# A change to a kernel

A Trainium2 kernel in raw Bass. Each change is traced through the code before it is run; then its result is given, and at the end why.

## The inputs

The reference program's inputs, by name, type and shape:

~~~text
L0_attn_resid: float32 [4, 1024, 1024]
L0_attn_Wq: float32 [1024, 1024]
L0_attn_Wk: float32 [1024, 256]
L0_attn_Wv: float32 [1024, 256]
L0_attn_Wo: float32 [1024, 1024]
L0_ffn_lora_A: float32 [8, 16, 1024]
L0_ffn_lora_B: float32 [8, 1024, 16]
L0_ffn_W: float32 [1024, 1024]
L0_ffn_bias: float32 [1024]
L0_ffn_lora_weights: float32 [8]
L0_c: float32 [4, 1024]
L0_wmod: float32 [1024, 6144]
~~~

## The kernel

This version passes the check below. Parts that the changes do not touch are left out, as marked.

~~~python
from contextlib import ExitStack
import concourse.bass as bass
from concourse import mybir
from concourse.alu_op_type import AluOpType as ALU
import math
import numpy as np
F32 = mybir.dt.float32
F32R = mybir.dt.float32r
BF16 = mybir.dt.bfloat16
ACT = mybir.ActivationFunctionType
AX = mybir.AxisListType
P = 128
B, T, D = 4, 1024, 1024
H, KV, DH = 32, 8, 32
G = H // KV
DC = D // P
TT = T // P
HALF = 512
NMOD = 6
NLORA, RANK = 8, 16
LORA_SCALE = 2.0
EPS = 1e-5
SM_SCALE = 1.0 / math.sqrt(DH)
MASKED = -1e30
MHI, MLO = 3 * DH, 3 * DH + 1
KS = MLO + 1
CHUNKS = [("k", 0), ("k", 1), ("v", 0), ("v", 1)] + [("q", g) for g in range(KV)]
NC = len(CHUNKS)
HB = 2 * B
NG = B * KV
ROPED = [c for c in range(NC) if CHUNKS[c][0] != "v"]
NRP = len(ROPED)
XB = 4
STAGES = 2
PPS, TPS, QF, QST = 3, 2, 2, 3
TURN_V = {3: 0, 4: 1}
TURN_H = {5: (0, 1), 6: (2, 3), 7: (4, 5), 8: (6, 7)}
HEADS_Q, HEADS_K = 2, 4
EXP_UNITS = []
for _hf in range(2):
    for _j in range(4 * _hf + 4):
        _lo = max(HALF * _hf, P * _j)
        _n = HALF * (_hf + 1) - _lo
        for _hs in ([(0, 1), (2, 3)] if _n > 256 else [(0, 1, 2, 3)]):
            EXP_UNITS.append((_hf, _j, _hs, _lo, _n))
NE = len(EXP_UNITS)
DIAGONAL = [u for u in range(NE) if EXP_UNITS[u][3] == P * EXP_UNITS[u][1]]
ND = len(DIAGONAL)
RING_UNITS = [u for u in range(NE) if EXP_UNITS[u][1] > 0]
NR = len(RING_UNITS)
TAIL_FROM = {0: 4, 1: 7}
QUADS = [[u for u in range(NE) if EXP_UNITS[u][:2] == k] for k in sorted(set(e[:2] for e in EXP_UNITS))]
NQ = len(QUADS)
QUAD_OF = {u: q for q in range(NQ) for u in QUADS[q]}
FIRST_OF = [min(u for u in range(NE) if EXP_UNITS[u][0] == hf) for hf in range(2)]
LAST_OF = [max(u for u in range(NE) if EXP_UNITS[u][0] == hf) for hf in range(2)]
FIRST_QUAD, LAST_QUAD = [QUAD_OF[u] for u in FIRST_OF], [3, NQ - 1]
TAIL = [[u for u in RING_UNITS if EXP_UNITS[u][0] == hf and EXP_UNITS[u][1] >= TAIL_FROM[hf]] for hf in range(2)]
POOL_ADDS = [u for u in RING_UNITS if u not in TAIL[0] + TAIL[1]]
NP = len(POOL_ADDS)
POOL_DONE = [sum(EXP_UNITS[u][0] <= hf for u in POOL_ADDS) for hf in range(2)]
MAX_UNITS = []
for _i in range(TT):
    _n = P * (_i + 1)
    for _lo in range(0, _n, HALF):
        _w = min(HALF, _n - _lo)
        _per = HALF // _w if _w in (P, 2 * P) else 1
        for _h in range(0, G, _per):
            MAX_UNITS.append((_i, _lo, _w, tuple(range(_h, _h + _per)), _lo + _w == _n))
NM = len(MAX_UNITS)
LARGE = 3.4028234e38
WIDE = [i for i in range(TT) if P * (i + 1) > HALF]
RING = 12
BATCH = 2
QS = 3
SS, MS = 2, 3
LAG = 2
SUM_AT = {1: 6, 0: 12}
AHEAD = 5
TURN_AT = 17
INV_AT = (9, 12, 15)
FETCH_AT, FIRST_AT, LORA_AT = (25, 2), (26, 3), (28, 13)
SCALE_AT, SPLIT_HI_AT, SPLIT_LO_AT, COEF_AT = (26, 12), (27, 10), (28, 3), (29, 10)
PARTS = [(2, 4), (3, 9), (4, 14), (5, 19)]
MOD_AT, MOD_OUT, MOD_IN = 3, 8, 13
QUARTER = D // 4
MAX_TICK = [m * NE // NM - AHEAD for m in range(NM)]
def group_steps(n):
    steps = []
    for u in range(NE):
        if n < NG:
            steps.append(("scores", n, u))
        for at, t in ((n + 1, u), (n + 2, u - NE)):
            if at < NG:
                steps += [("max", at, m) for m in range(NM) if MAX_TICK[m] == t]
        for hf in range(2):
            at = n - 1 if hf else n
            if u == SUM_AT[hf] and 0 <= at < NG:
                steps.append(("sum", at, hf))
        if n + 1 < NG and u == TURN_AT:
            steps.append(("turn", n + 1))
        if n % KV == 0 and 0 < n < NG and u in INV_AT:
            steps.append((("inv_in", "inv", "inv_out")[INV_AT.index(u)], n // KV - 1))
        for kind, at in (("fetch", FETCH_AT), ("first", FIRST_AT), ("scale", SCALE_AT), ("split_hi", SPLIT_HI_AT),
                         ("split_lo", SPLIT_LO_AT), ("lora", LORA_AT), ("coef", COEF_AT)):
            if (n, u) == at:
                steps.append((kind, 0))
        for i, (part, group) in enumerate(PARTS):
            if n == group and u in (MOD_AT, MOD_OUT, MOD_IN):
                steps.append(({MOD_AT: "mod", MOD_OUT: "mod_out", MOD_IN: "mod_in"}[u], i))
        at, v = (n, u - LAG) if u >= LAG else (n - 1, u - LAG + NE)
        if 0 <= at < NG and v == QUADS[QUAD_OF[v]][-1] and QUAD_OF[v] % BATCH == BATCH - 1:
            steps += [("values", at, q) for q in range(QUAD_OF[v] - BATCH + 1, QUAD_OF[v] + 1)]
    return steps
STEPS = [s for n in range(NG + 1) for s in group_steps(n)]
FIRST_MAXIMA = [(0, m) for m in range(NM)] + [(1, m) for m in range(NM) if MAX_TICK[m] < 0]
UNIT_AT = {}
for _c in range(1, NC):
    for _k in (range(1, DC - 1) if _c in (3, 4) else range(1, DC, 2)):
        if len(UNIT_AT) < len(FIRST_MAXIMA):
            UNIT_AT[len(UNIT_AT)] = (_c, _k)
assert len(UNIT_AT) == len(FIRST_MAXIMA)
TURN_FIRST = NM + 2
SMALL = [s for s in STEPS if s[0] in ("max", "turn", "sum", "mod")]
BANK = {s: i % MS for i, s in enumerate(SMALL)}
BEFORE = {s: SMALL[i - MS] if i >= MS else None for i, s in enumerate(SMALL)}
class Signal:
    def __init__(self, nc, ctx, name, per, step=1, start=0):
        self.sem, self.per, self.step, self.start = ctx.enter_context(nc.semaphore(name)), per, step, start
    def at(self, rnd, k):
        rnd, later = rnd if isinstance(rnd, tuple) else (rnd, 0)
        return rnd * (self.per * self.step) + (k + later * self.per) * self.step + self.start
class Count:
    def __init__(self, nc, ctx, name, step=1):
        self.sem, self.step = ctx.enter_context(nc.semaphore(name)), step
    def at(self, k):
        return k * self.step
class Early:
    def __init__(self, nc, ctx):
        def sb(name, shape, dt=F32):
            return ctx.enter_context(nc.sbuf_tensor(name, shape, dt))
        self.w_hi = sb("w_hi", [P, NC, DC, P], F32R)
        self.xt = [sb(f"x_in{i}", [P, D]) for i in range(XB)]
        with ExitStack() as before:
            self.wm0 = before.enter_context(nc.sbuf_tensor("wm0", [P, DC // 2, 4, HALF], F32))
        self.h0 = [sb("h_hi0", [P, DC, HALF], F32R), sb("h_lo0", [P, DC, HALF], F32R)]
        self.raw = [sb(f"w_raw{i}", [P, DC, P]) for i in range(STAGES)]
        self.hf = [sb(f"h_raw{i}", [P, HALF]) for i in range(TPS)]
class Shared:
    def __init__(self, nc, ctx):
        def sb(name, shape, dt=F32):
            return ctx.enter_context(nc.sbuf_tensor(name, shape, dt))
        q0, self.V, q1 = sb("q_stack0", [P, G, T], F32R), sb("v", [P, 2, TT, KV * DH]), sb("q_stack1", [P, G, T], F32R)
        self.qs, self.ks = [q0, q1], [sb(f"k_stack{i}", [P, T], F32R) for i in range(2)]
        self.maskS = sb("mask_q_k", [P, 2, G, P], BF16)[:, 0, :, :]
        self.identr = sb("ident_b", [P, 2, P], BF16)[:, 0, :]
        self.mhl = sb("neg_max_hilo", [P, P], F32R)[:, :]
        self.mrow = sb("neg_max_rows", [2 * G * TT, P], F32R)[:, :]
        self.negm = sb("neg_max", [P, 2, G, TT])[:, :, :, :]
        self.mfull = sb("neg_max_and_hi", [P, G * TT, 2])[:, :, :]
        def count(name, step=1):
            return Count(nc, ctx, name, step)
        self.s_st = [count(f"stack_loaded{i}", 16 * 6) for i in range(QS)]
        self.s_v = [count(f"v_loaded{i}", 16) for i in range(2)]
        self.s_p1, self.s_mx, self.s_mc, self.s_mh, self.s_ml, self.s_mt, self.s_me = (count(n) for n in (
            "max_scores", "max_taken", "max_joined", "max_hi", "max_lo", "max_turned", "max_rows"))
        self.s_mr = [count(f"max_stacked{i}", 32) for i in range(QS)]
        self.s_qs = [count(f"qk_stored{i}", 16) for i in range(QST)]
        self.s_vs = count("v_stored", 16)
        self.init = count("max_init")
def fetch_stack(sp, sh, qs, ks, qk_in, n):
    b, g, s = n // KV, n % KV, n % QS
    for row, part in enumerate((0, 0, 1)):
        sp.dma_start(qs[DH * row:DH * row + DH, :, :].bitcast(F32),
                     qk_in[b, HEADS_Q + g, part].rearrange("(h d) t -> d h t", d=DH)).then_inc(sh.s_st[s].sem, 16)
    for row, part in enumerate((0, 1, 0)):
        k = DH * (g % HEADS_K)
        sp.dma_start(ks[DH * row:DH * row + DH, :].bitcast(F32),
                     qk_in[b, g // HEADS_K, part, k:k + DH, :]).then_inc(sh.s_st[s].sem, 16)
def fetch_v(sp, sh, v_in, b):
    sp.dma_start(sh.V[:, b % 2, :, :], v_in[b].rearrange("(i p) d -> p i d", p=P)).then_inc(sh.s_v[b % 2].sem, 16)
def stack_rows(sp, sh, qs, n):
    sp.wait_ge(sh.s_me.sem, sh.s_me.at(n + 1))
    for i in range(2):
        sp.dma_start(qs[MHI + i:MHI + i + 1, :, :].rearrange("a h (i n) -> a (h i) n", n=P).bitcast(F32),
                     sh.mrow[G * TT * i:G * TT * (i + 1), :].bitcast(F32)).then_inc(sh.s_mr[n % QS].sem, 16)
def max_product(nc, sh, qs, ks, bank, m):
    i, lo, w, hs, diag = MAX_UNITS[m]
    dst = bank[:, 0:len(hs) * w].rearrange("p (h n) -> p h n", h=len(hs))
    first = diag and w == P
    if first:
        nc.tensor.matmul(dst[:, :, :], sh.identr, sh.maskS[:, 0:len(hs), :], start=True, stop=False)
    for a, h in enumerate(hs):
        last = nc.tensor.matmul(dst[:, a, :], qs[0:MHI, h, i * P:(i + 1) * P], ks[0:MHI, lo:lo + w],
                                start=not first and (a == 0 or not diag), stop=not diag or first and a == len(hs) - 1)
    if diag and not first:
        last = nc.tensor.matmul(dst[:, :, w - P:w], sh.identr, sh.maskS[:, 0:len(hs), :], start=False, stop=True)
    last.then_inc(sh.s_p1.sem, 1)
def max_reduce(nc, dve, sh, bank, n, m):
    i, lo, w, hs, diag = MAX_UNITS[m]
    dve.wait_ge(sh.s_p1.sem, sh.s_p1.at(NM * n + m + 1))
    if m == 0 and n:
        dve.wait_ge(sh.s_ml.sem, sh.s_ml.at(n))
    src = bank[:, 0:len(hs) * w].rearrange("p (h n) -> p h n", h=len(hs))
    nc.vector.tensor_reduce(sh.negm[:, lo // HALF, hs[0]:hs[-1] + 1, i:i + 1], src, AX.X, ALU.max,
                            negate=True).then_inc(sh.s_mx.sem, 1)
def max_split(nc, dve, sh, n):
    both = sh.negm.rearrange("p s h i -> p (h i) s")
    dve.wait_ge(sh.s_mx.sem, sh.s_mx.at(NM * (n + 1)))
    nc.vector.tensor_reduce(sh.mfull[:, :, 0:1], both, AX.X, ALU.min).then_inc(sh.s_mc.sem, 1)
    nc.vector.tensor_reduce(sh.mfull[:, :, 1:2].bitcast(F32R), both, AX.X, ALU.min, negate=True).then_inc(sh.s_mc.sem, 1)
    if n:
        dve.wait_ge(sh.s_mt.sem, sh.s_mt.at(n))
    nc.vector.tensor_reduce(sh.mhl[:, 0:G * TT].rearrange("p (c o) -> p c o", o=1), both, AX.X, ALU.min
                            ).then_inc(sh.s_mh.sem, 1)
    dve.wait_ge(sh.s_mc.sem, sh.s_mc.at(2 * n + 2))
    with nc.allow_low_precision(reason="the low half: two terms, rounded once"):
        nc.vector.tensor_reduce(sh.mhl[:, G * TT:2 * G * TT].rearrange("p (c o) -> p c o", o=1), sh.mfull, AX.X, ALU.add
                                ).then_inc(sh.s_ml.sem, 1)
def qkv(nc, early, sh, consts, x_in, wq_in, wk_in, wv_in, c_in, wmod_in, silu_cols, mod_cols, rope_in, qk_out, v_out):
    x_t = x_in.rearrange("b (t p) d -> (b t) p d", p=P)
    with ExitStack() as ctx:
        def sb(name, shape, dt=F32):
            return ctx.enter_context(nc.sbuf_tensor(name, shape, dt))
        with ExitStack() as before:
            wm1 = before.enter_context(nc.sbuf_tensor("wm1", [P, DC // 2, 4, HALF], F32))
        h1 = [sb("h_hi1", [P, DC, HALF], F32R)[:, :, :], sb("h_lo1", [P, DC, HALF], F32R)[:, :, :]]
        h = [[t[:, :, :] for t in early.h0], h1]
        w_lo_rows = sb("w_lo", [P, NC, DC, P], F32R)
        w = [[t[:, c, :, :] for c in range(NC)] for t in (early.w_hi, w_lo_rows)]
        wm = [(early.wm0, wm1)[k // 4][:, k % 4, :, :] for k in range(DC)]
        qst = [sb(f"roped_hilo{i}", [P, 2, HALF], F32R) for i in range(QST)]
        vst = sb("v_rows", [P, 4, P])
        crow, erow, srow = (qst[i][0:B, :, :].rearrange("p a n -> p (a n)").bitcast(F32) for i in range(3))
        mrows = vst[:, :, :].rearrange("p i d -> p (i d)")
        qf = [sb(f"proj_raw{i}", [P, HALF]) for i in range(QF)]
        qc, rot = sb("proj_cos", [P, HALF]), sb("proj_rot", [P, HALF])
        xt = early.xt
        rope = sb("rope", [P, 2, T])
        hf = early.hf
        stats, mv, sd = sb("stats", [P, 4, 12]), sb("mean_var", [P, 4, 2]), sb("std", [P, 4, 4])
        ident = consts[:, 0:P]
        raw = [t[:, :, :] for t in early.raw]
        pps = [ctx.enter_context(nc.psum_tensor(f"proj_ps{i}", [P, HALF], F32)) for i in range(PPS)]
        tps = [ctx.enter_context(nc.psum_tensor(f"turn_ps{i}", [P, HALF], F32)) for i in range(TPS)]
        vps = ctx.enter_context(nc.psum_tensor("v_ps", [P, HALF], F32))
        mps = ctx.enter_context(nc.psum_tensor("mod_ps", [P, HALF], F32))
        ups = ctx.enter_context(nc.psum_tensor("mod_turned", [P, HALF], F32))
        max_banks = [mps, ups] + tps
        def count(name, step=1):
            return Count(nc, ctx, name, step)
        s_x = [count(f"x_loaded{i}", 16) for i in range(XB)]
        s_raw = [count(f"w_loaded{i}", 16) for i in range(STAGES)]
        s_rope = count("rope_loaded", 16)
        s_bn, s_ag, s_ve, s_sd, s_rs, s_nb = (count(n) for n in (
            "bn_stats", "bn_aggr", "var_eps", "std_ready", "rstd_ready", "shift_ready"))
        s_xh, s_tp, s_hs, s_hh, s_hl = (count(n) for n in (
            "x_normed", "x_turned", "h_ready", "h_hi_ready", "h_lo_ready"))
        s_wh, s_wl = count("w_hi_ready"), count("w_lo_ready")
        s_pj, s_pe = count("projected"), count("proj_taken")
        s_rc, s_sh, s_rm, s_rp, s_rh, s_rl = (count(n) for n in (
            "cos_done", "rot_ready", "sin_done", "roped", "rope_hi", "rope_lo"))
        s_vt, s_vc = count("v_turned"), count("v_taken")
        s_qs, s_vs = sh.s_qs, sh.s_vs
        s_c, s_wm = count("c_loaded", 16), [count(f"wm_loaded{k}", 16) for k in range(DC)]
        s_ce, s_c1, s_cr, s_cs, s_ct, s_cz, s_cc = (count(n) for n in (
            "c_exp_done", "c_one_added", "c_divided", "silu_rows", "silu_turned", "silu_zeroed", "silu_ready"))
        s_ma, s_mr, s_mt, s_mc = (count(n) for n in ("mod_summed", "mod_taken", "mod_rows_turned", "mod_cols_ready"))
        block = ctx.enter_context(nc.Block())
        def roped(m, c):
            return NRP * m + ROPED.index(c)
        @block.sync
        def _(sp):
            def load_x(m):
                if m:
                    sp.wait_ge(s_tp.sem, s_tp.at(DC * m))
                for t in range(4):
                    sp.dma_start(xt[t][:, :], x_t[4 * m + t]).then_inc(s_x[t].sem, 16)
            def load_w(c):
                i = c % STAGES
                if c >= STAGES:
                    sp.wait_ge(s_wl.sem, s_wl.at(c - STAGES + 1))
                kind, n = CHUNKS[c]
                src = {"q": wq_in, "k": wk_in, "v": wv_in}[kind]
                sp.dma_start(raw[i],
                             src[:, n * P:(n + 1) * P].rearrange("(k p) n -> p k n", p=P)).then_inc(s_raw[i].sem, 16)
            def store_qk(m, c):
                kind, n = CHUNKS[c]
                r = roped(m, c)
                sp.wait_ge(s_rl.sem, s_rl.at(r + 1))
                sp.dma_start(qk_out[m // 2, n if kind == "k" else HEADS_Q + n, :, :,
                                    (m % 2) * HALF:(m % 2 + 1) * HALF].rearrange("a p n -> p a n"),
                             qst[r % QST][:, :, :].bitcast(F32)).then_inc(s_qs[r % QST].sem, 16)
            def store_v(m, c):
                n = CHUNKS[c][1]
                sp.wait_ge(s_vc.sem, s_vc.at(2 * m + n + 1))
                sp.dma_start(v_out[m // 2, (m % 2) * HALF:(m % 2 + 1) * HALF, n * P:(n + 1) * P].rearrange(
                    "(i p) d -> p i d", p=P), vst[:, :, :]).then_inc(s_vs.sem, 16)
            def load_wm(k):
                sp.dma_start(wm[k], wmod_in[k * P:(k + 1) * P, 0:4 * HALF].rearrange("p (q n) -> p q n", q=4)
                             ).then_inc(s_wm[k].sem, 16)
# ... lines 302 to 338 left out
        def _(act):
            def std(m):
                act.wait_ge(s_ve.sem, s_ve.at(m + 1))
                nc.scalar.activation(sd[:, :, 1:2], sd[:, :, 0:1], ACT.Sqrt).then_inc(s_sd.sem, 1)
            def norm(m, t):
                x = xt[t]
                act.wait_ge(s_nb.sem, s_nb.at(m + 1))
                nc.scalar.activation(x[:, :], x[:, :], ACT.Identity, scale=sd[:, t, 2:3], bias=sd[:, t, 3:4]
                                     ).then_inc(s_xh.sem, 1)
            def w_hi(c):
                i = c % STAGES
                act.wait_ge(s_raw[i].sem, s_raw[i].at(c // STAGES + 1))
                nc.scalar.activation(w[0][c], raw[i], ACT.Copy
                                     ).then_inc(s_wh.sem, 1)
            def h_hi(m, k):
                act.wait_ge(s_hs.sem, s_hs.at(DC * m + k + 1))
                if m >= 2 and k == 0:
                    act.wait_ge(s_pj.sem, s_pj.at(NC * (m - 1)))
                nc.scalar.activation(h[m % 2][0][:, k, :], hf[k % TPS][:, :], ACT.Copy).then_inc(s_hh.sem, 1)
            def take(m, c):
                e = NC * m + c
                act.wait_ge(s_pj.sem, s_pj.at(e + 1))
                if e >= QF:
                    m0, c0 = (e - QF) // NC, (e - QF) % NC
                    if CHUNKS[c0][0] == "v":
                        act.wait_ge(s_vt.sem, s_vt.at(2 * m0 + CHUNKS[c0][1] + 1))
                    else:
                        act.wait_ge(s_rc.sem, s_rc.at(roped(m0, c0) + 1))
                        act.wait_ge(s_sh.sem, s_sh.at(roped(m0, c0) + 1))
                nc.scalar.copy(qf[e % QF][:, :], pps[e % PPS][:, :]).then_inc(s_pe.sem, 1)
            def take_v(m, n):
                v = 2 * m + n
                act.wait_ge(s_vt.sem, s_vt.at(v + 1))
                if v:
                    act.wait_ge(s_vs.sem, s_vs.at(v))
                nc.scalar.copy(vst[:, :, :], vps[:, :].rearrange("p (i d) -> p i d", i=4)).then_inc(s_vc.sem, 1)
            def rope_hi(m, c):
                r = roped(m, c)
                act.wait_ge(s_rp.sem, s_rp.at(r + 1))
                nc.scalar.activation(qst[r % QST][:, 0, :], qst[r % QST][:, 1, :].bitcast(F32), ACT.Copy
                                     ).then_inc(s_rh.sem, 1)
# ... lines 380 to 420 left out
            def moments(m, t):
                dve.wait_ge(s_x[t].sem, s_x[t].at(m + 1))
                if m and t == 0:
                    dve.wait_ge(s_xh.sem, s_xh.at(4 * m))
                for d in range(2):
                    last = nc.vector.bn_stats(stats[:, t, 6 * d:6 * d + 6], xt[t][:, d * HALF:(d + 1) * HALF])
                last.then_inc(s_bn.sem, 1)
                dve.wait_ge(s_bn.sem, s_bn.at(4 * m + t + 1))
                nc.vector.bn_aggr(mv[:, t, :], stats[:, t, :]).then_inc(s_ag.sem, 1)
                if t == 3:
                    dve.wait_ge(s_ag.sem, s_ag.at(4 * m + 4))
                    nc.vector.tensor_scalar(sd[:, :, 0:1], mv[:, :, 1:2], EPS, None, ALU.add).then_inc(s_ve.sem, 1)
            def rstd(m):
                dve.wait_ge(s_sd.sem, s_sd.at(m + 1))
                nc.vector.reciprocal(sd[:, :, 2:3], sd[:, :, 1:2]).then_inc(s_rs.sem, 1)
                dve.wait_ge(s_rs.sem, s_rs.at(m + 1))
                nc.vector.scalar_tensor_tensor(out=sd[:, :, 3:4], in0=mv[:, :, 0:1], scalar=-1.0, in1=sd[:, :, 2:3],
                                               op0=ALU.mult, op1=ALU.mult).then_inc(s_nb.sem, 1)
            def modulate(m, k):
                n = DC * m + k
                dve.wait_ge(s_tp.sem, s_tp.at(n + 1))
                if n >= TPS:
                    dve.wait_ge(s_hl.sem, s_hl.at(n - TPS + 1))
                b = m // 2
                nc.vector.tensor_scalar(hf[n % TPS][:, :], tps[n % TPS][:, :],
                                        mod_cols[:, k, 0, b:b + 1], mod_cols[:, k, 1, b:b + 1],
                                        ALU.mult, ALU.add).then_inc(s_hs.sem, 1)
# ... lines 448 to 514 left out
            def w_lo(c):
                i = c % STAGES
                pool.wait_ge(s_wh.sem, s_wh.at(c + 1))
                nc.gpsimd.tensor_tensor(w[1][c], raw[i], w[0][c].bitcast(F32), ALU.subtract).then_inc(s_wl.sem, 1)
            def h_lo(m, k):
                pool.wait_ge(s_hh.sem, s_hh.at(DC * m + k + 1))
                nc.gpsimd.tensor_tensor(h[m % 2][1][:, k, :], hf[k % TPS][:, :], h[m % 2][0][:, k, :].bitcast(F32),
                                        ALU.subtract).then_inc(s_hl.sem, 1)
            def rope_lo(m, c):
                r = roped(m, c)
                pool.wait_ge(s_rh.sem, s_rh.at(r + 1))
                lo = qst[r % QST][:, 1, :]
                nc.gpsimd.tensor_tensor(lo, lo.bitcast(F32), qst[r % QST][:, 0, :].bitcast(F32), ALU.subtract
                                        ).then_inc(s_rl.sem, 1)
# ... lines 529 to 552 left out
            def turn_h(m, k):
                n = DC * m + k
                if k == 0:
                    pe.wait_ge(s_xh.sem, s_xh.at(4 * (m + 1)))
                if n >= TPS:
                    pe.wait_ge(s_hs.sem, s_hs.at(n - TPS + 1))
                for t in range(4):
                    last = nc.tensor.transpose(tps[n % TPS][:, t * P:(t + 1) * P],
                                               xt[t][:, k * P:(k + 1) * P], ident)
                last.then_inc(s_tp.sem, 1)
# ... lines 563 to 592 left out
            def turn_v(m, n):
                v, e = 2 * m + n, NC * m + 2 + n
                pe.wait_ge(s_pe.sem, s_pe.at(e + 1))
                if v:
                    pe.wait_ge(s_vc.sem, s_vc.at(v))
                for i in range(4):
                    last = nc.tensor.transpose(vps[:, i * P:(i + 1) * P], qf[e % QF][:, i * P:(i + 1) * P], ident)
                last.then_inc(s_vt.sem, 1)
# ... lines 601 to 627 left out
def attention(nc, sh, consts, qk_in, v_in, wmod_in, silu_cols, mod_cols, modv, pre, cs, wo_in, la_in, lb_in, lw_in, s_pre, ctx_out, sums_out, inv_t):
    with ExitStack() as ctx:
        def sb(name, shape, dt=F32):
            return ctx.enter_context(nc.sbuf_tensor(name, shape, dt))
        qs = sh.qs + [sb("q_stack2", [P, G, T], F32R)]
        ks = sh.ks + [sb("k_stack2", [P, T], F32R)]
        V = sh.V
# ... lines 635 to 645 left out
        sc = [ctx.enter_context(nc.psum_tensor(f"scores{i}", [P, 2 * HALF], F32)) for i in range(SS)]
        mp = [ctx.enter_context(nc.psum_tensor(f"scores_q{i}", [P, HALF], F32)) for i in range(MS)]
        cps = ctx.enter_context(nc.psum_tensor("ctx_ps", [P, HALF], F32))
        def count(name, step=1):
            return Count(nc, ctx, name, step)
# ... lines 651 to 662 left out
        def ring_place(g, u):
            r = NR * g + RING_UNITS.index(u)
            before = r - RING
            return r % RING, None if before < 0 else (before // NR, RING_UNITS[before % NR])
        def probs(g, u):
            hf, j, hs, lo, n = EXP_UNITS[u]
            if j == 0:
                return acc[:, g % 2, hf, hs[0]:hs[-1] + 1, :]
            v = ring[:, ring_place(g, u)[0], :]
            if n > 256:
                return v.rearrange("p (h n) -> p h n", h=2)[:, :, 0:n]
            return v[:, 0:G * n].rearrange("p (h n) -> p h n", h=G)
        def scores_of(n, u):
            w, t = EXP_UNITS[u][4], sc[(NE * n + u) % SS]
            return (t[:, :].rearrange("p (h n) -> p h n", h=2)[:, :, 0:w] if w > 256
                    else t[:, 0:G * w].rearrange("p (h n) -> p h n", h=G))
        def wait_bank(pe, step):
            before = BEFORE[step]
            if before is None:
                return
            if before[0] == "max":
                pe.wait_ge(s_mx.sem, s_mx.at(NM * before[1] + before[2] + 1))
            elif before[0] == "mod":
                pe.wait_ge(s_mo.sem, s_mo.at(before[1] + 1))
            elif before[0] == "turn":
                pe.wait_ge(s_me.sem, s_me.at(before[1] + 1))
            else:
                pe.wait_ge(s_st2.sem, s_st2.at(2 * before[1] + before[2] + 1))
        @block.sync
        def _(sp):
            def load_v(b):
                if b >= 2:
                    sp.wait_ge(s_pv.sem, s_pv.at(NQ * KV * (b - 1)))
                sp.wait_ge(sh.s_vs.sem, sh.s_vs.at(4 * (b + 1)))
                fetch_v(sp, sh, v_in, b)
            def load_stack(n):
                if n >= QS:
                    sp.wait_ge(s_p2.sem, s_p2.at(NE * (n - QS + 1)))
                if n % KV == 0:
                    for i in range(QST):
                        sp.wait_ge(sh.s_qs[i].sem, sh.s_qs[i].at(len([r for r in range(2 * (n // KV + 1) * NRP) if r % QST == i])))
                fetch_stack(sp, sh, qs[n % QS], ks[n % QS], qk_in, n)
            def store_ctx(n, hf):
                sp.wait_ge(s_ce.sem, s_ce.at(2 * n + hf + 1))
                sp.dma_start(ctx_out[n // KV, n % KV, :, hf * HALF:(hf + 1) * HALF], cf[:, hf, :]).then_inc(s_co[hf].sem, 16)
            def store_sums(n, hf):
                sp.wait_ge(s_st2.sem, s_st2.at(2 * n + hf + 1))
                sp.dma_start(sums_out[n // KV, n % KV, :, hf * HALF:(hf + 1) * HALF], cn[0:P:DH, hf, :]
                             ).then_inc(s_so[hf].sem, 16)
            def load_part(i):
                if i:
                    sp.wait_ge(s_md.sem, s_md.at(i))
                part = PARTS[i][0]
                sp.dma_start(wm, wmod_in[:, part * D:(part + 1) * D].rearrange("(k p) n -> p k n", p=P)
                             ).then_inc(s_wm.sem, 16)
            def store_part(i):
                sp.wait_ge(s_mo.sem, s_mo.at(i + 1))
                for q in range(4):
                    at = PARTS[i][0] * D + q * QUARTER
                    sp.dma_start(modv[:, at:at + QUARTER], mrow4[DH * q:DH * q + B]).then_inc(s_ms.sem, 16)
            def load_cols(i):
                part = PARTS[i][0]
                if part in (3, 4):
                    sp.wait_ge(s_ms.sem, s_ms.at(i + 1))
                    for b in range(B):
                        sp.dma_start(mod_cols[:, :, 6 - part, b:b + 1],
                                     modv[b, part * D:(part + 1) * D].rearrange("(k p a) -> p k a", p=P, a=1),
                                     allow_slow_non_contiguous=True).then_inc(s_mq.sem, 16)
            def flat(t, b):
                return t[b].rearrange("k h t -> (k h t)").rearrange("(p n) -> p n", p=P)
            def load_sums(b):
                for hf in range(2):
                    sp.wait_ge(s_so[hf].sem, s_so[hf].at(KV * (b + 1)))
                if b:
                    sp.wait_ge(s_is.sem, s_is.at(b))
                sp.dma_start(inv, flat(sums_out, b)).then_inc(s_il.sem, 16)
            def store_inv(b):
                sp.wait_ge(s_iv.sem, s_iv.at(b + 1))
                sp.dma_start(flat(inv_t, b), inv).then_inc(s_is.sem, 16)
            def fetch_weights():
                sp.wait_ge(s_md.sem, s_md.at(len(PARTS)))
                sp.dma_start(pre[:, 0:DC, :], wo_in.rearrange("(k p) n -> p k n", p=P)).then_inc(s_pre[0], 16)
            def fetch_first():
                sp.wait_ge(s_is.sem, s_is.at(B - 1))
                sp.wait_ge(s_ms.sem, s_ms.at(len(PARTS)))
                sp.dma_start(pre[:, DC, :].rearrange("p (k n) -> p k n", k=DC),
                             ctx_out[0, :, :, 0:P].rearrange("k p n -> p k n")).then_inc(s_pre[1], 16)
                for h in range(G):
                    sp.dma_start(pre[DH * h:DH * (h + 1), DC + 1, :].rearrange("p (k n) -> p k n", k=DC),
                                 inv_t[0:1, :, h, 0:P].broadcast_to([DH, KV, P])).then_inc(s_pre[1], 16)
            for step in STEPS:
                kind, n = step[0], step[1]
                if kind == "scores" and step[2] == 0:
                    if n + 2 < NG:
                        load_stack(n + 2)
                    if n == 1:
# ... lines 759 to 792 left out
            for hf in range(2):
                sp.wait_ge(s_co[hf].sem, s_co[hf].at(NG))
                sp.wait_ge(s_so[hf].sem, s_so[hf].at(NG))
        @block.scalar
        def _(act):
            def exp(n, u):
                hf, j, hs, lo, w = EXP_UNITS[u]
                if u in DIAGONAL:
                    act.wait_ge(s_dm.sem, s_dm.at(ND * n + DIAGONAL.index(u) + 1))
                else:
                    act.wait_ge(s_p2.sem, s_p2.at(NE * n + u + 1))
                if j == 0:
                    if n >= 2:
                        act.wait_ge(s_sm.sem, s_sm.at(2 * (n - 2) + hf + 1))
                else:
                    place, before = ring_place(n, u)
                    if n == 0 and place == 0 and not before:
# ... lines 810 to 812 left out
                    if before:
                        act.wait_ge(s_pv.sem, s_pv.at(NQ * before[0] + QUAD_OF[before[1]] + 1))
                        if before[1] in TAIL[0] + TAIL[1] or before[0] == NG - 1:
                            act.wait_ge(s_sm.sem, s_sm.at(2 * before[0] + EXP_UNITS[before[1]][0] + 1))
                        else:
                            act.wait_ge(s_ap.sem, s_ap.at(NP * before[0] + POOL_ADDS.index(before[1]) + 1))
                p, src = probs(n, u), scores_of(n, u)
                if w == P:
                    nc.scalar.activation(p, src, ACT.Exp, scale=SM_SCALE).then_inc(s_ex.sem, 2)
                else:
                    per = len(hs) // 2
                    for a in range(2):
                        nc.scalar.activation(p[:, a * per:(a + 1) * per, :], src[:, a * per:(a + 1) * per, :], ACT.Exp,
                                             scale=SM_SCALE).then_inc(s_ex.sem, 1)
            def take_ctx(n, hf):
                act.wait_ge(s_pv.sem, s_pv.at(NQ * n + LAST_QUAD[hf] + 1))
                if n:
                    act.wait_ge(s_co[hf].sem, s_co[hf].at(n))
                nc.scalar.copy(cf[:, hf, :], cps[:, :]).then_inc(s_ce.sem, 1)
            def take_sums(n, hf):
                act.wait_ge(s_sm.sem, s_sm.at(2 * n + hf + 1))
                if n:
                    act.wait_ge(s_so[hf].sem, s_so[hf].at(n))
                nc.scalar.copy(cn[:, hf, :], mp[BANK[("sum", n, hf)]][:, :]).then_inc(s_st2.sem, 1)
            def take_turned(n):
                act.wait_ge(s_mt.sem, s_mt.at(n + 1))
                if n:
                    before = (n - 1) % QS
                    act.wait_ge(s_mr[before].sem, s_mr[before].at((n - 1) // QS + 1))
                nc.scalar.activation(mrow, mp[BANK[("turn", n)]][0:2 * G * TT, 0:P], ACT.Copy
                                     ).then_inc(s_me.sem, 1)
            def first_hi():
                act.wait_ge(s_fc.sem, s_fc.at(1))
                nc.scalar.activation(cs[0][:, :, :], pre[:, DC, :].rearrange("p (k n) -> p k n", k=DC), ACT.Copy
                                     ).then_inc(s_fh.sem, 1)
# ... lines 848 to 865 left out
        def _(dve):
            nc.vector.memset(ones[:, :], 1.0).then_inc(init.sem, 1)
            def mask_diagonal(n, u):
                at, heads = scores_of(n, u)[:, :, 0:P], len(EXP_UNITS[u][2])
                dve.wait_ge(s_p2.sem, s_p2.at(NE * n + u + 1))
                nc.vector.tensor_tensor(at, at, consts[:, 2 * P:3 * P].rearrange("p (a n) -> p a n", a=1).broadcast_to([P, heads, P]),
                                        ALU.add).then_inc(s_dm.sem, 1)
            def mod_rows(i):
# ... lines 874 to 878 left out
                if part in (2, 5):
# ... lines 880 to 885 left out
                    nc.vector.scalar_tensor_tensor(out=mrow4, in0=high, scalar=-1.0, in1=mag,
                                                   op0=ALU.add, op1=ALU.mult).then_inc(s_mo.sem, 1)
                else:
                    nc.vector.tensor_scalar(mrow4, row, 1.0 if part == 4 else 0.0, None, ALU.add
                                            ).then_inc(s_mo.sem, 1)
            for step in STEPS:
# ... lines 892 to 904 left out
        def _(pool):
            nc.gpsimd.memset(ks[2][MHI:MHI + DH, :].bitcast(F32), 1.0).then_inc(init.sem, 1)
            def add(n, u):
                hf, j, hs, lo, w = EXP_UNITS[u]
                place = POOL_ADDS.index(u)
                same = [p for p in range(place) if EXP_UNITS[POOL_ADDS[p]][0] == hf and set(EXP_UNITS[POOL_ADDS[p]][2]) & set(hs)]
                pool.wait_ge(s_ex.sem, s_ex.at(NE * n + u + 1))
                pool.wait_ge(s_pv.sem, s_pv.at(NQ * n + FIRST_QUAD[hf] + 1))
                if same:
                    pool.wait_ge(s_ap.sem, s_ap.at(NP * n + same[-1] + 1))
                a = acc[:, n % 2, hf, hs[0]:hs[-1] + 1, lo - hf * HALF:HALF]
                nc.gpsimd.tensor_tensor(a, a, probs(n, u), ALU.add).then_inc(s_ap.sem, 1)
            def first_scale():
                pool.wait_ge(s_pre[1], 16 * (1 + G))
                nc.gpsimd.tensor_tensor(pre[:, DC, :], pre[:, DC, :], pre[:, DC + 1, :], ALU.mult).then_inc(s_fc.sem, 1)
            def first_lo():
                pool.wait_ge(s_fh.sem, s_fh.at(1))
                nc.gpsimd.tensor_tensor(cs[1][:, :, :], pre[:, DC, :].rearrange("p (k n) -> p k n", k=DC),
                                        cs[0][:, :, :].bitcast(F32), ALU.subtract).then_inc(s_pre[2], 1)
            for step in STEPS:
                if step[0] == "values" and step[1] < NG - 1:
                    for u in QUADS[step[2]]:
                        if u in POOL_ADDS:
# ... lines 928 to 933 left out
        def _(pe):
            pe.wait_ge(init.sem, 2)
            def scores(n, u):
                hf, j, hs, lo, w = EXP_UNITS[u]
                at = NE * n + u
                if u == 0:
                    pe.wait_ge(s_mr[n % QS].sem, s_mr[n % QS].at(n // QS + 1))
                per = 1 if w > 256 else HALF // w
                o = [sc[at % SS][:, a * HALF:a * HALF + per * w].rearrange("p (h n) -> p h n", h=per)
                     for a in range(len(hs) // per)]
# ... lines 944 to 950 left out
            def max_scores(n, m):
                if m == 0:
                    pe.wait_ge(s_st[n % QS].sem, s_st[n % QS].at(n // QS + 1))
                wait_bank(pe, ("max", n, m))
                max_product(nc, sh, qs[n % QS], ks[n % QS], mp[BANK[("max", n, m)]], m)
            def values(n, q):
# ... lines 957 to 969 left out
                last.then_inc(s_pv.sem, 1)
                if n == NG - 1:
                    last_sums(q)
            def last_sums(q):
                hf, j, hs, lo, w = EXP_UNITS[QUADS[q][0]]
                n, step = NG - 1, ("sum", NG - 1, hf)
                if j == 0:
                    wait_bank(pe, step)
                for u in QUADS[q]:
                    p = probs(n, u)
                    for a, h in enumerate(EXP_UNITS[u][2]):
                        last = nc.tensor.matmul(mp[BANK[step]][DH * h:DH * (h + 1), lo - hf * HALF:HALF], ones[:, :], p[:, a, :],
                                                start=(j == 0), stop=(j == 4 * hf + 3))
                if q == LAST_QUAD[hf]:
                    last.then_inc(s_sm.sem, 1)
            def turn(n):
                pe.wait_ge(s_ml.sem, s_ml.at(n + 1))
                wait_bank(pe, ("turn", n))
                nc.tensor.transpose(mp[BANK[("turn", n)]][:, 0:P], mhl.bitcast(F32), ident).then_inc(s_mt.sem, 1)
# ... lines 989 to 1001 left out
            def mod(i):
                wait_bank(pe, ("mod", i))
                pe.wait_ge(s_wm.sem, s_wm.at(i + 1))
                for k in range(DC):
                    for q in range(4):
                        last = nc.tensor.matmul(mp[BANK[("mod", i)]][DH * q:DH * (q + 1), 0:QUARTER], silu_cols[:, k, :],
                                                wm[:, k, q * QUARTER:(q + 1) * QUARTER], start=(k == 0), stop=(k == DC - 1))
                last.then_inc(s_md.sem, 1)
            for step in STEPS:
# ... lines 1011 to 1017 left out
                elif kind == "values":
                    values(n, step[2])
                elif kind == "sum" and n < NG - 1:
                    sums(n, step[2])
                elif kind == "turn":
                    turn(n)
def linear_half(nc, consts, x_in, pre, cs0, s_pre, wt_in, bias_in, modv, mod_cols, ctx_in, sums_in, inv_t, out):
    NT = B * TT
    x_t = x_in.rearrange("b (t p) d -> (b t) p d", p=P)
    out_t = out.rearrange("b (t p) d -> (b t) p d", p=P)
    XR = 4
    with ExitStack() as ctx:
        def sb(name, shape, dt=F32):
            return ctx.enter_context(nc.sbuf_tensor(name, shape, dt))
# ... lines 1032 to 1048 left out
        po = [ctx.enter_context(nc.psum_tensor(f"po{i}", [P, HALF], F32)) for i in range(2)]
        pf = [ctx.enter_context(nc.psum_tensor(f"pf{i}", [P, HALF], F32)) for i in range(2)]
        pt = [ctx.enter_context(nc.psum_tensor(f"pt{i}", [P, HALF], F32)) for i in range(2)]
        pw = [ctx.enter_context(nc.psum_tensor(f"pw{i}", [P, HALF], F32)) for i in range(2)]
        xh = xm
        def sig(name, per, step=1):
            return Signal(nc, ctx, name, per, step)
        passed_dve = ctx.enter_context(nc.semaphore("passed_dve2"))
        p_sum = ctx.enter_context(nc.semaphore("prep_sums"))
        p_wt = [ctx.enter_context(nc.semaphore(f"prep_wt{c}")) for c in range(DC)]
        p_hi, p_lo, p_lp, p_wa, p_eh, p_el, p_inv, p_put = (ctx.enter_context(nc.semaphore(n)) for n in (
# ... lines 1060 to 1075 left out
        LORA = [pf, pw, pt, pf, pw, pt, pf, pw]
        LORA_BEFORE = [None, None, None, 0, 1, 2, 3, 4]
        def steps(eng, tile, prologue):
            prologue()
            with eng.Fori(0, B - 1) as b:
                for t in range(TT):
                    tile(b * TT + t, b, t, False)
            for t in range(TT):
                tile((B - 1) * TT + t, B - 1, t, True)
        @block.sync
        def _(sp):
            def load_x(i, slot, rnd):
                sp.wait_ge(s_pre[0], 16)
                sp.dma_start(xr[slot], x_t[bass.ds(i, 1)].rearrange("a p d -> (a p) d")).then_inc(s_x[slot].sem, 16)
            def load_ctx(i, b, t, cf=cf, ri=ri):
                if not isinstance(b, int):
                    sp.wait_ge(s_pre[0], 16)
                sp.dma_start(cf, ctx_in[bass.ds(b, 1), :, :, t * P:(t + 1) * P].rearrange("a k p n -> p (a k) n")
                             ).then_inc(s_c.sem, 16)
                for h in range(G):
                    sp.dma_start(ri[DH * h:DH * (h + 1), :, :],
                                 inv_t[bass.ds(b, 1), :, h, t * P:(t + 1) * P].broadcast_to([DH, KV, P])
                                 ).then_inc(s_c.sem, 16)
            def load_ga(b):
                sp.wait_ge(s_pre[0], 16)
                sp.dma_start(ga[:, :], modv[bass.ds(b, 1), 2 * D:3 * D].broadcast_to([P, D])).then_inc(s_ga.sem, 16)
            def load_gb(b):
                sp.wait_ge(s_pre[0], 16)
                sp.dma_start(gb, modv[bass.ds(b, 1), 5 * D:6 * D].broadcast_to([P, D])).then_inc(s_gb.sem, 16)
                sp.dma_start(gbias, bias_in.rearrange("(a n) -> a n", a=1).broadcast_to([P, D])).then_inc(s_gb.sem, 16)
# ... lines 1106 to 1146 left out
            def ctx_hi(i, slot, cf=cf):
                act.wait_ge(s_cm.sem, s_cm.at(i, 1))
                nc.scalar.activation(cs[slot][0][:, :, :], cf, ACT.Copy).then_inc(s_ch.sem, 1)
            def normalize(i, slot):
                act.wait_ge(s_ve.sem, s_ve.at(i, 1))
                nc.scalar.activation(sd[:, 1:2], sd[:, 0:1], ACT.Sqrt).then_inc(s_sd.sem, 1)
                act.wait_ge(s_nb.sem, s_nb.at(i, 1))
                nc.scalar.activation(xn[:, :], xr[slot], ACT.Identity, scale=sd[:, 2:3], bias=sd[:, 3:4]
                                     ).then_inc(s_xh.sem, 1)
            def wo_hi(c):
                nc.scalar.activation(wo[0][:, c, :], pre[:, c, :], ACT.Copy).then_inc(p_hi, 1)
            def we_hi(c):
                act.wait_ge(p_wa, 2 * c + 2)
                nc.scalar.activation(we[0][:, c, :], pre[:, c, :], ACT.Copy).then_inc(p_eh, 1)
            def prologue():
                act.wait_ge(s_pre[0], 16)
                for c in range(DC):
                    wo_hi(c)
                ctx_hi(1, 1, cf1)
                for c in range(3):
                    we_hi(c)
                normalize(0, 0)
                for c in range(3, DC):
                    we_hi(c)
            def tile(i, b, t, last):
                for h in range(2):
                    act.wait_ge(s_hf.sem, s_hf.at(i, h + 1))
                    nc.scalar.activation(hs[0][:, 4 * h:4 * h + 4, :],
                                         xh[:, h * HALF:(h + 1) * HALF].rearrange("p (k n) -> p k n", k=4), ACT.Copy
                                         ).then_inc(s_hh.sem, 1)
                if not (last and t + 2 >= TT):
                    act.wait_ge(s_wo.sem, s_wo.at(i, 2))
                    ctx_hi(i + 2, t % 2)
                if not (last and t + 1 >= TT):
                    act.wait_ge(s_ht.sem, s_ht.at(i, 2))
                    normalize(i + 1, (t + 1) % XR)
            steps(act, tile, prologue)
        @block.vector
        def _(dve):
            def set_mod(b):
                nc.vector.tensor_copy(cur[:, :, :], mod_cols[:, :, 2:4, bass.ds(b, 1)].rearrange(
                    "p k c a -> p k (c a)")).then_inc(s_cur.sem, 1)
                dve.wait_ge(s_cur.sem, s_cur.at(b, 1))
# ... lines 1190 to 1212 left out
            def s_x_at(i, slot):
                return s_x[slot].at((i - slot) // XR, 1) if isinstance(i, int) else 4 * (i - slot) + 16
            def wo_lo(c):
                dve.wait_ge(p_hi, c + 1)
                nc.vector.tensor_tensor(wo[1][:, c, :], pre[:, c, :], wo[0][:, c, :].bitcast(F32), ALU.subtract
                                        ).then_inc(p_lo, 1)
            def add_lora(c):
                dve.wait_ge(p_wt[c], 16)
                for h in range(2):
                    part = pre[:, c, h * HALF:(h + 1) * HALF]
                    dve.wait_ge(p_lp, 2 * c + h + 1)
                    nc.vector.tensor_tensor(part, LORA[c][h][:, :], part, ALU.add).then_inc(p_wa, 1)
            def prologue():
                for c in range(DC):
                    wo_lo(c)
                dve.wait_ge(p_sum, 16)
                nc.vector.reciprocal(inv, inv).then_inc(p_inv, 1)
                set_mod(0)
                for c in range(3):
                    add_lora(c)
                residual(0, 0, 0, True)
                for c in range(3, DC):
                    add_lora(c)
# ... lines 1236 to 1259 left out
            def ctx_scale(i, cf=cf, ri=ri):
                pool.wait_ge(s_c.sem, s_c.at(i, 1))
                nc.gpsimd.tensor_tensor(cf, cf, ri, ALU.mult).then_inc(s_cm.sem, 1)
            def ctx_lo(i, slot, cf=cf):
                pool.wait_ge(s_ch.sem, s_ch.at(i, 1))
                nc.gpsimd.tensor_tensor(cs[slot][1][:, :, :], cf, cs[slot][0][:, :, :].bitcast(F32),
                                        ALU.subtract).then_inc(s_cl.sem, 1)
            def set_gbias(b):
                pool.wait_ge(s_gb.sem, s_gb.at(b, 1))
                nc.gpsimd.tensor_tensor(gbias, gbias, gb, ALU.mult).then_inc(s_gm.sem, 1)
                pool.wait_ge(s_gm.sem, s_gm.at(b, 1))
            def we_lo(c):
                pool.wait_ge(p_eh, c + 1)
                op = nc.gpsimd.tensor_tensor(we[1][:, c, :], pre[:, c, :], we[0][:, c, :].bitcast(F32), ALU.subtract)
                op.then_inc(p_el, 1)
            def prologue():
                pool.wait_ge(p_lo, DC)
                ctx_scale(1, cf1, ri1)
                ctx_lo(1, 1, cf1)
                for c in range(DC):
                    we_lo(c)
                pool.wait_ge(p_el, DC)
                nc.gpsimd.memset(prime[:, :], 0.0).then_inc(s_pf.sem, 2)
# ... lines 1283 to 1304 left out
            def out_proj(i, slot):
                pe.wait_ge(s_cl.sem, s_cl.at(i, 1))
                for h in range(2):
                    for k in range(DC):
                        for n, (a, w) in enumerate(((0, 0), (0, 1), (1, 0))):
                            last = nc.tensor.matmul(po[h][:, :], cs[slot][a][:, k, :], wo[w][:, k, h * HALF:(h + 1) * HALF],
                                                    start=(k == 0 and n == 0), stop=(k == DC - 1 and n == 2))
                    last.then_inc(s_wo.sem, 1)
            def lora(c):
                if LORA_BEFORE[c] is not None:
                    pe.wait_ge(p_wa, 2 * LORA_BEFORE[c] + 2)
                for h in range(2):
                    nc.tensor.matmul(LORA[c][h][:, :], la[:, c * P:(c + 1) * P], lb[:, h * HALF:(h + 1) * HALF],
                                     start=True, stop=True).then_inc(p_lp, 1)
            def first_half(h):
                for k in range(DC):
                    if h == 0:
                        pe.wait_ge(p_lo, k + 1)
                    for n, (a, w) in enumerate(((0, 0), (0, 1), (1, 0))):
                        last = nc.tensor.matmul(po[h][:, :], cs[0][a][:, k, :], wo[w][:, k, h * HALF:(h + 1) * HALF],
                                                start=(k == 0 and n == 0), stop=(k == DC - 1 and n == 2))
                last.then_inc(s_wo.sem, 1)
            def prologue():
                pe.wait_ge(s_pre[3], 48)
                pe.wait_ge(s_pre[4], 1)
                for c in range(3):
                    lora(c)
                pe.wait_ge(s_pre[2], 1)
                first_half(0)
                first_half(1)
                for c in range(3, DC):
                    lora(c)
                pe.wait_ge(p_wa, 2 * 5 + 2)
# ... lines 1338 to 1356 left out
def build(nc, x, wq, wk, wv, wo, la, lb, w, bias, lw, c, wmod, const, rope, out):
    modv = nc.dram_tensor("modv", [B, NMOD * D], F32).ap()
    qk_t = nc.dram_tensor("qk_t", [B, HEADS_Q + KV, 2, P, T], F32).ap()
    v_t = nc.dram_tensor("v_t", [B, T, KV * DH], F32).ap()
    ctx_t = nc.dram_tensor("ctx_t", [B, KV, P, T], F32).ap()
    sums_t = nc.dram_tensor("sums_t", [B, KV, G, T], F32).ap()
    inv_t = nc.dram_tensor("inv_t", [B, KV, G, T], F32).ap()
    with ExitStack() as ctx:
        consts = ctx.enter_context(nc.sbuf_tensor("consts", [P, 3 * P], F32))
        mod_cols = ctx.enter_context(nc.sbuf_tensor("mod_cols", [P, DC, 4, B], F32))
        silu_cols = ctx.enter_context(nc.sbuf_tensor("silu_cols", [P, DC, DH], F32))
        s_k = ctx.enter_context(nc.semaphore("consts_loaded"))
        with nc.Block() as block:
            @block.sync
            def _(sp):
                sp.dma_start(consts[:, :], const).then_inc(s_k, 16)
                sp.wait_ge(s_k, 16)
        with ExitStack() as first:
            early = Early(nc, first)
        pre = ctx.enter_context(nc.sbuf_tensor("prefetched", [P, DC + 2, D], F32))
        cs = [ctx.enter_context(nc.sbuf_tensor(f"ctx_{n}0", [P, DC, P], F32R)) for n in ("hi", "lo")]
        s_pre = [ctx.enter_context(nc.semaphore(n)) for n in ("wo_fetched", "first_ctx_fetched", "first_ctx_ready",  "lora_fetched", "lora_a_scaled")]
# ... lines 1379 to 1403 left out
_INS = ["L0_attn_resid", "L0_attn_Wq", "L0_attn_Wk", "L0_attn_Wv", "L0_attn_Wo", "L0_ffn_lora_A", "L0_ffn_lora_B",
        "L0_ffn_W", "L0_ffn_bias", "L0_ffn_lora_weights", "L0_c", "L0_wmod"]
def kernel(**inputs):
# ... lines 1407 to 1415 left out
    args = [nc.dram_tensor(n, a.shape, mybir.dt.from_np(a.dtype), kind="ExternalInput").ap() for n, a in arrays.items()]
    args.append(nc.dram_tensor("out", (B, T, D), F32, kind="ExternalOutput").ap())
# ... lines 1418 to 1421 left out
~~~

## The check

Each version is built for the chip and then run in the instruction-level simulator with its race detector on. The run must end, and the outputs must be finite and agree with the reference within bounds. A version can fail by a data race, a semaphore race, a deadlock, NaN or inf, wrong values, a read of memory that it has not written, or a refusal by the build. The simulator fills memory that was never written with NaN and refuses most reads of bytes that still belong to an earlier tile.

## Change 1, to the kernel above

~~~diff
--- before.py
+++ after.py
@@ -75,7 +75,7 @@
 QS = 3
 SS, MS = 2, 3
 LAG = 2
-SUM_AT = {1: 6, 0: 12}
+SUM_AT = {1: 9, 0: 16}
 AHEAD = 5
 TURN_AT = 17
 INV_AT = (9, 12, 15)
~~~

### Trace

1. The diff has one hunk. `SUM_AT` goes from `{1: 6, 0: 12}` to `{1: 9, 0: 16}`. It moves the steps `("sum", n - 1, 1)` and `("sum", n, 0)` in `STEPS`, hence in `SMALL`, `BANK` and `BEFORE`. It touches the three `mp` banks, `acc`, the ring, and `s_sm`, `s_st2` and `s_so`.

2. Unit numbers. For half 0, j=0 and j=1 give two units each, then one each: u0 to u5. For half 1, j=0..5 give two each (u6 to u17), then u18 and u19. So NE=20 and NQ=12, with q0..q3 in half 0. By `v = u - LAG` and BATCH=2, values q0,q1 come at u=5, q2,q3 at u=7, q4,q5 at u=11, q6,q7 at u=15, q8,q9 at u=19, and q10,q11 at u=1 of the next group.

3. Are the inputs of a sum ready? Half 0 ends its values at u=7 and half 1 at u=1 of the next group, and the Pool adds follow those steps. Both new places, 16 and 9, come later than that, so more time has passed than before. The body of `sums` is left out.

4. Does a later sum block the ring? `TAIL[1]` is [19] and `TAIL[0]` is empty; NR=16. Unit 19 of group g has r=16g+15, so its place returns at 16(g+1)+11, which is u=15. `exp(g+1, 15)` waits for `s_sm.at(2g+2)`, raised by the sum at u=9. PE issues that sum before scores 15, so no cycle forms. The wait for j=0 concerns group n-2 and closes easily.

5. Does `load_sums` at u=9 still follow its store? In `group_steps` the sum is appended before the `INV_AT` entries of the same u. SP therefore meets the sum step first, and the wait on `s_so` counts the store of group n-1. No cycle is visible there.

6. Banks near the end. `MAX_TICK` ends at 19-5=14, so the last max of group 31 falls in group 30 at u=14. The tail of `SMALL` is: last max, sum(30,0) at u=16, turn(31) at u=17, sum(30,1) at group 31 u=9, sum(31,0) at u=16, sum(31,1) at group 32 u=9. Name the banks X, Y, Z for sum(30,0), turn(31), sum(30,1). Then sum(31,0) takes X and sum(31,1) takes Y. Their `BEFORE` entries are sum(30,0) and turn(31), both already issued when `last_sums` begins at u=5 and u=11. No deadlock from `wait_bank`.

7. Does the count on `s_sm` keep its order? `take_sums` waits `s_sm.at(2 * n + hf + 1)`, which assumes (30,0), (30,1), (31,0), (31,1). In middle groups the sums run at group n u=16, group n+1 u=9, group n+1 u=16, so that order holds.

8. The last group differs: `values` calls `last_sums(q)` when `n == NG - 1`, and `if q == LAST_QUAD[hf]: last.then_inc(s_sm.sem, 1)` fires with `LAST_QUAD[0]` = 3. That is at group 31, u=7. With the old value 6, sum(30,1) preceded it. With 9 it follows: `s_sm` is 61 after sum(30,0), becomes 62 from (31,0) at u=7, and only becomes 63 from sum(30,1) at u=9.

9. Who waits for 62? `take_sums(30, 1)` waits `s_sm.at(62)` and then runs `nc.scalar.copy(cn[:, hf, :], mp[BANK[("sum", n, hf)]][:, :])` on bank Z. The wait is met by the matmuls into X, before the sum into Z has been issued. Could another wait cover it? An `exp` up to unit 9 depends on scores at most up to (31,9), which precede the sum on PE. `s_co` and `s_so` say nothing of Z. The ACT dispatch loop is left out, but this function's printed waits carry no ordering on sum(30,1).

10. So ScalarE reads Z while TensorE may be writing it, with nothing ordering the two. The Trainium skill (PSUM page) states that two engines on one bank and quadrant at the same time collide and need a semaphore guard. The bytes read would be stale maxima, finite, and go through `store_sums` into the inverses; wrong values would follow. Both increments come from PE, in a fixed program order, so no ambiguous increment arises.

11. Weighing. Banks, ring and SP order close. The swapped increment in group 31 does not: the copy of sum(30,1) is released by another sum. The unordered read against the PE write of bank Z should be met first, ahead of the value comparison. Forecast: a data race.

Verdict before the run: it fails with a data race (chance of passing: 4 in 100).

### Result

The version failed with a data race.

~~~text
PsumBankConflict: PSUM bank conflict (core 0): PE WRITE(scores_q1) and the earlier Activation READ(scores_q1) both use PSUM bank 5, partitions 0-31, and nothing orders them: the earlier instruction is Activation instruction #1672 and engine PE is only synchronized with Activation instructions through #1666.
Prior Instruction I-9993 : ACT TensorCopy wait:S[sums_stored1]>=480 out=[dt.float32@prob_sums_set+512:[[1024, 128], [1, 512]]] in=[dt.float32@scores_q1_set:[[512, 128], [1, 512]]]  update:S[sums_taken]++1
Current Instruction I-23683 :  PE Matmult wait:S[max_taken]>=1216 out=[dt.float32@scores_q1_set:[[512, 32], [1, 512]]] in=[dt.float32@p_sum_set+2048:[[8192, 128], [1, 512]], dt.float32@ones_v_set:[[32, 128], [1, 32]]] start_tensor_calc=True stop_tensor_calc=False tile_size=(128, 32) tile_position=(0, 0) 
~~~

## Trying a fix

Steps 8 and 9 found this: the message's TensorCopy (`sums_stored1`>=480) is `take_sums(30, 1)`; its Matmult (`max_taken`>=1216) is sum(30,1), on `scores_q1`. In group 31 alone, sum(30,1) must precede `values` at u=7, restoring `s_sm` order; elsewhere `SUM_AT` can stay.

~~~diff
--- before.py
+++ after.py
@@ -96,5 +96,6 @@
         for hf in range(2):
             at = n - 1 if hf else n
-            if u == SUM_AT[hf] and 0 <= at < NG:
+            place = min(SUM_AT[hf], LAST_OF[0] + LAG) if hf and n == NG - 1 else SUM_AT[hf]
+            if u == place and 0 <= at < NG:
                 steps.append(("sum", at, hf))
         if n + 1 < NG and u == TURN_AT:
~~~

`LAST_OF[0] + LAG` is 7, and at one u `group_steps` appends the sum before the values. So `s_sm` reaches 62 from sum(30,1) and 63 from group 31. The order in `SMALL` is unchanged, hence so are `BANK` and `BEFORE`. The inputs end at u=1, one unit before even the old place 6. The remaining risk is a fault beyond group 31 or in left-out dispatch lines, which the early stop could have hidden. Chance of passing: 90 in 100.

The patched version passed the check.

The pass bears out the order of increments that the patch restores; the patched version was not run on a chip. The try also rests on lines left out: that `sums` raises `s_sm` once for each half, and where ScalarE calls `take_sums`, are inferred from the printed waits and the message. The patch cures the fault: sum(30,1) now raises `s_sm` before `last_sums` first does in group 31. It gives up place 9 for that one sum, which goes to 7. In the forecast, "one unit before even the old place 6" is false: u=1 lies five units before 6.

## Why change 1 failed

The deciding rule comes from the code: a counting wait covers a producer only if the awaited value cannot be reached without the increment of that producer or of a later instruction on its engine. In the passing kernel, 6 before 7 protected these lines.

A chip would be harmed (not run): the copy can take bytes that are not the sums, and the Trainium skill's PSUM page says a colliding read mostly returns wrong data.

The trace in hindsight. The trace's forecast was right. Steps 8 and 9 decided it.

Step 4 says the wait 2g+2 is "raised by the sum at u=9"; for g = 30 that value, 62, is raised by `last_sums` at u=7 in the failing version. The reuse still closes, since scores (31,15) follow sum(30,1) on PE.

Step 10's "stale maxima" are score products left by the last `max_product`; the maxima go to `negm`.

Step 3 closes on "more time has passed", not on a wait, with `sums` left out. Step 5 rests partly on unseen dispatch. The patched version keeps 9 and 16 everywhere except for sum(30,1), and its pass settles the doubts of steps 3 to 5 for the simulator.

To carry over. When a change moves steps whose completions share one counting semaphore, recheck for each wait which increments can reach its value. Do this in the middle groups and also in the first and last, where another routine such as `last_sums` may raise the same count from a different place.
